# A change to a kernel

A Trainium2 kernel in raw Bass. Each change is traced through the code before it is run; then its result is given, and at the end why.

## The inputs

The reference program's inputs, by name, type and shape:

~~~text
x: float32 [2, 256, 512]
ctx_4096: float32 [2, 512, 512]
L0_attn_w_qkv: float32 [768, 512]
L0_attn_w_o: float32 [512, 512]
L0_xattn_x1_scale: float32 [1]
L0_xattn_x1_zp: float32 [1]
L0_xattn_x2_scale: float32 [1]
L0_xattn_x2_zp: float32 [1]
L0_ffn_W: float32 [512, 512]
L0_ffn_b: float32 [512]
L0_ffn_A: float32 [8, 512, 16]
L0_ffn_B: float32 [8, 16, 512]
L0_ffn_p_scores: float32 [8]
L1_attn_Wq: float32 [512, 512]
L1_attn_bq: float32 [512]
L1_attn_Wk: float32 [512, 512]
L1_attn_bk: float32 [512]
L1_attn_Wv: float32 [512, 512]
L1_attn_bv: float32 [512]
L1_attn_Wo: float32 [512, 512]
L1_attn_bo: float32 [512]
L1_xattn_Wq: float32 [1536, 512]
L1_xattn_Wk: float32 [384, 512]
L1_xattn_Wv: float32 [384, 512]
L1_xattn_Wo: float32 [512, 1536]
L1_ffn_W: float32 [512, 512]
L1_ffn_b: float32 [512]
L1_ffn_A: float32 [8, 16, 512]
L1_ffn_B: float32 [8, 512, 16]
L1_ffn_router_W: float32 [8, 512]
L1_ffn_router_b: float32 [8]
~~~

## The kernel

This version passes the check below. Parts that the changes do not touch are left out, as marked.

~~~python
from contextlib import ExitStack
import numpy as np
import concourse.bass as bass
from concourse import mybir
F32 = mybir.dt.float32
BF16 = mybir.dt.bfloat16
ALU = mybir.AluOpType
ACT = mybir.ActivationFunctionType
AX = mybir.AxisListType
P = 128
B, SEQ, D = 2, 256, 512
CTX = 512
T = B * SEQ
NT = T // P
TB = SEQ // P
DC = D // P
H, HD = 32, 16
KV0 = 8
XH, XKV, XD = 16, 4, 96
XG = XH // XKV
KEYS = CTX + SEQ
KT = KEYS // P
ER = 128
NE, RANK = 8, 16
GH = 4
NG = H // GH
HALF = H // 2
NGH = NG // 2
STK = 96
PARTS = 6
EPS = 1e-5
ROUND = 1.5 * 2.0 ** 23
QMAX = 255.0
MID = 128.0
Q_START, Q_END = 107, SEQ - 1
KB = 256
# ... lines 37 to 127 stand in the diff
    place = {}
    turn = {"R": 0, "AB": 0, "S": 0, "O": 0}
    seen = {}
    def take(name, slot):
# ... lines 132 to 135 left out
        lo, n = SLOTS[slot]
        waits = []
        for other, (olo, on) in SLOTS.items():
            if olo < lo + n and lo < olo + on and used[other] > seen.get((slot, other), 0):
                waits.append((other, used[other]))
# ... lines 141 to 143 left out
    for st in steps:
# ... lines 145 to 161 left out
        elif k in ("peakT", "values", "attnT", "out", "ctxsum", "quantT", "quantmm", "xT",
                   "ctxK", "ctxV", "latK", "latV", "xq"):
# ... lines 164 to 182 left out
                take(st + (i,), "O")
        elif k == "xout":
            take(st, "O")
# ... lines 186 to 192 stand in the diff
    place = plan_psum(steps)
    with ExitStack() as ctx:
        def sb(name, shape, dt=F32):
            return ctx.enter_context(nc.sbuf_tensor(name, shape, dt))
# ... lines 197 to 199 left out
        wts = sb("wts", [P, 52 * KB])
        def weight(at, width, chunks=DC):
            return wts[:, at * KB:at * KB + chunks * width].rearrange("p (c n) -> p c n", c=chunks)
# ... lines 203 to 216 stand in the diff
        qstack = att[:, 0:16 * KB].bitcast(BF16).rearrange("p (h t) -> p h t", h=H)
        kstack = att[:, 16 * KB:32 * KB].bitcast(BF16).rearrange("p (h t) -> p h t", h=H)
        qtok = att[:, 32 * KB:44 * KB].bitcast(BF16).rearrange("p (t h s d) -> p t h s d", t=TB, h=H, s=PARTS)
        ktok = att[:, 44 * KB:56 * KB].bitcast(BF16).rearrange("p (t h s d) -> p t h s d", t=TB, h=H, s=PARTS)
        expd = att[:, 56 * KB:68 * KB].rearrange("p (i n) -> p i n", i=2)
        outT = att[:, 68 * KB:76 * KB].rearrange("p (g t) -> p g t", g=NG)
# ... lines 223 to 230 stand in the diff
        qkf = tmp[:, 0:8 * KB].rearrange("p (i n) -> p i n", i=2)
# ... lines 232 to 250 stand in the diff
        tables = sb("tables", [P, 3 * P + H], BF16)
        identb, causalQ, causalK = (tables[:, i * P:(i + 1) * P] for i in range(3))
        pick = tables[0:STK, 3 * P:3 * P + H]
        onesb = sb("onesb", [P, P], BF16)
        rope = sb("rope", [P, TB, 2, HD])
        nmax = sb("nmax", [P, 2, TB, HALF])
# ... lines 257 to 263 stand in the diff
        powers = sb("powers", [P, 4])
        pexp = sb("pexp", [P, 1])
        xmax = sb("xmax", [P, 4])
        xnb = sb("xnb", [P, 4])
# ... lines 268 to 281 left out
        def arrived(eng, name):
            eng.wait_ge(landed[name], 16 * LANDS.get(name, 1))
# ... lines 284 to 287 left out
        ctx_scaled = sem("ctx_scaled")
        ctx_quant = sem("ctx_quant")
        part1_ready = sem("part1_ready")
        rest1_ready = sem("rest1_ready")
        part2_ready = sem("part2_ready")
        tok_ready = sem("tok_ready")
        npart_ready = sem("npart_ready")
        x_ready = sem("x_ready")
        xres_ready = sem("xres_ready")
        a1_ready = sem("a1_ready")
        rs_ready = sem("rs_ready")
        sq_ready = sem("sq_ready")
# ... lines 300 to 303 left out
        route_exp = sem("route_exp")
        route_ready = sem("route_ready")
        var_ready = sem("var_ready")
        rstd_ready = sem("rstd_ready")
        norms_ready = sem("norms_ready")
        stored = sem("stored")
        def region(name):
            lo, n = SLOTS[place[name][0]]
            return psum[:, lo * BANK:(lo + n) * BANK]
        def take(name):
            for other, n in place[name][2]:
                nc.tensor.wait_ge(free[other], n)
            return region(name)
        def give(ins, name):
            ins.then_inc(full[place[name][0]], 1)
        def filled(eng, name):
            eng.wait_ge(full[place[name][0]], place[name][1])
            return region(name)
        def release(ins, name):
            ins.then_inc(free[place[name][0]], 1)
        def released(eng, name):
            eng.wait_ge(free[place[name][0]], place[name][1])
        def stack_names(L, b, half):
            n = 1 if L == 0 else 2
            return [("stack", L, b, half, w, tl, i) for tl in range(TB) for w, c in (("q", 2), ("k", n))
                    for i in range(c)]
        def wait_xvalue(eng, u):
            if u % XG == XG - 1:
# ... lines 332 to 339 stand in the diff
            def w(dst, src, name):
                sp.dma_start(dst, src).then_inc(landed[name], 16)
            def chunks(name):
                return io[name].rearrange("(c p) n -> p c n", p=P)
            def row(name):
                return io[name].partition_broadcast(P)
# ... lines 346 to 353 left out
            w(ctxn, io["ctx"].rearrange("b (c p) n -> p b c n", p=P), "ctxn")
            w(x[:, :, :], io["x"].rearrange("(t p) n -> p t n", p=P), "x")
            w(wo0, chunks("wo0"), "wo0")
            w(wf0, chunks("wf0"), "wf0")
# ... lines 358 to 388 stand in the diff
                sp.dma_start(io["out"][t * P:(t + 1) * P, :], x[:, t, :]).then_inc(stored, 16)
            sp.wait_ge(stored, 16 * NT)
        @block.gpsimd
        def _(pool):
            chain = [0]
            def link(ins):
                chain[0] += 1
                ins.then_inc(pool_chain, 1)
                pool.wait_ge(pool_chain, chain[0])
            arrived(pool, "tables")
            nc.gpsimd.tensor_copy(tables[:, :], tables_f).then_inc(tables_ready, 1)
# ... lines 400 to 435 stand in the diff
            V = nc.vector
            def link(ins):
# ... lines 438 to 457 stand in the diff
            link(V.tensor_tensor(qs[:, 4:5], qs[:, 0:1], qs[:, 2:3], ALU.mult))
            link(V.tensor_scalar(qs[:, 5:6], qs[:, 1:2], -1.0, MID, ALU.mult, ALU.add))
            link(V.tensor_scalar(qs[:, 6:7], qs[:, 3:4], -1.0, MID, ALU.mult, ALU.add))
            link(V.tensor_tensor(qs[:, 5:6], qs[:, 5:6], qs[:, 4:5], ALU.mult))
            link(V.tensor_tensor(qs[:, 7:8], qs[:, 6:7], qs[:, 4:5], ALU.mult))
            link(V.tensor_scalar(qs[:, 6:7], qs[:, 6:7], float(CTX), None, ALU.mult))
            for st in steps:
                k = st[0]
                if k == "proj":
                    _, L, t = st
                    pi = L * NT + t
                    ps = filled(dve, st)
# ... lines 470 to 476 stand in the diff
                        nh = H + KV0
                        buf = tmp[:, 0:8 * KB]
                        src = ps[:, 0:nh * HD].rearrange("p (h d) -> p h d", h=nh)
                        rot = buf[:, 0:nh * HD]
                        crs = buf[:, nh * HD:2 * nh * HD]
                        crs_h = crs.rearrange("p (h d) -> p h d", h=nh)
                        cos, sin = rope[:, t % TB, 0, :], rope[:, t % TB, 1, :]
                        def over_heads(a):
                            return a.unsqueeze(1).broadcast_to([P, nh, a.shape[-1]])
                        V.tensor_tensor(rot.rearrange("p (h d) -> p h d", h=nh), src, over_heads(cos), ALU.mult)
                        V.tensor_tensor(crs_h[:, :, 0:8], src[:, :, 8:16], over_heads(sin[:, 0:8]), ALU.mult)
                        V.tensor_tensor(crs_h[:, :, 8:16], src[:, :, 0:8], over_heads(sin[:, 8:16]), ALU.mult)
                        if t == 0:
                            dve.wait_ge(cleared, 3)
                        link(V.tensor_copy(vaug[:, t, 0:KV0, 0:HD],
# ... lines 492 to 498 stand in the diff
                        qk = qkf[:, t % 2, :]
                        V.tensor_tensor(qk[:, 0:D], ps[:, 0:D], bq1, ALU.add)
                        V.tensor_tensor(qk[:, D:2 * D], ps[:, D:2 * D], bk1, ALU.add)
# ... lines 502 to 525 stand in the diff
                        for i in range(2):
                            name = st + ("q", tl, i)
                            ps = filled(dve, name)
                            h0 = half * HALF + i * 8
# ... lines 530 to 532 left out
                elif k == "peak":
                    _, L, b, g = st
                    half, j = divmod(g, NGH)
# ... lines 536 to 540 left out
                elif k == "peakT":
                    _, L, b, half = st
                    dve.wait_ge(free["A"], place[("peak", L, b, half * NGH + NGH - 1)][1])
# ... lines 544 to 550 left out
                    V.tensor_tensor(part[2], m, part[1], ALU.subtract).then_inc(npart_ready, 1)
# ... lines 552 to 555 left out
                elif k == "heads":
                    _, L, b = st
                    for tl in range(TB):
                        for half in range(2):
# ... lines 560 to 563 left out
                            ins = V.tensor_tensor(atok[:, tl, half * 256:(half + 1) * 256].rearrange("p (h d) -> p h d", h=HALF),
                                                  ps[:, :, 0:HD], rd.unsqueeze(2).broadcast_to([P, HALF, HD]), ALU.mult)
                            release(ins, name)
                elif k == "out":
                    _, L, t = st
# ... lines 569 to 582 stand in the diff
                    if t >= 2:
                        dve.wait_ge(rs_ready, t - 1)
                        filled(dve, ("quantT", t - 2))
                    V.tensor_scalar(a1[:, t % 2, :], v, ROUND + QMAX, ROUND + MID, ALU.min, ALU.subtract).then_inc(a1_ready, 1)
# ... lines 587 to 626 stand in the diff
                    ins = V.tensor_copy(qT[b][0:XD, h, :], ps[0:XD, 0:SEQ])
                    release(ins, st)
                elif k == "xscore":
# ... lines 630 to 635 left out
                    V.tensor_scalar(xnb[:, u % 4:u % 4 + 1], xmax[:, u % 4:u % 4 + 1], -float(XD) ** -0.5, None,
                                    ALU.mult).then_inc(xnb_ready, 1)
# ... lines 638 to 645 left out
                elif k == "xvalue":
                    _, t, h = st
                    if h % XG == XG - 1:
# ... lines 649 to 663 stand in the diff
                        arrived(dve, "route")
                    for t in range(TB * b, TB * b + TB):
                        released(dve, ("xT", 4, t))
                    link(V.reduce_sum(xbar[:, b, :], xT[:, :, b * SEQ + Q_START:b * SEQ + Q_END], AX.X))
                    V.tensor_scalar(xbar[:, b, :], xbar[:, b, :], 1.0 / (Q_END - Q_START), None,
                                    ALU.mult).then_inc(xbar_ready, 1)
# ... lines 670 to 679 left out
                    V.tensor_scalar(sm[:, 4:5], sm[:, 3:4], sm[:, 2:3], 2.0, ALU.mult, ALU.mult).then_inc(route_ready, 1)
        @block.scalar
        def _(act):
            A = nc.scalar
            def parts(dst, src, n, copies):
                return A.activation(dst, src.unsqueeze(2).broadcast_to([P, n, copies, HD]), ACT.Copy)
            for st in steps:
                k = st[0]
                if k == "proj":
                    _, L, t = st
                    pi = L * NT + t
                    tl = t % TB
                    nk = KV0 if L == 0 else H
                    qk = tmp[:, 0:8 * KB] if L == 0 else qkf[:, t % 2, :]
                    q = qk[:, 0:H * HD].rearrange("p (h d) -> p h d", h=H)
                    kk = qk[:, H * HD:(H + nk) * HD].rearrange("p (h d) -> p h d", h=nk)
                    released(act, st)
                    if t >= TB or L == 1:
                        lastb = ("stack", L, 0, 1) if t >= TB else ("stack", 0, 1, 1)
                        for nm in stack_names(*lastb[1:]):
                            filled(act, nm)
                    parts(qtok[:, tl, :, 0:3, :], q, H, 3).then_inc(part1_ready, 1)
# ... lines 702 to 707 stand in the diff
                    A.activation(ktok[:, tl, 0:nk, 1:5:3, :], kk.unsqueeze(2).broadcast_to([P, nk, 2, HD]),
                                 ACT.Copy).then_inc(part2_ready, 1)
                elif k == "stack":
                    _, L, b, half = st
# ... lines 712 to 731 left out
                elif k == "attnT":
                    _, L, t = st
                    ps = filled(act, st)
                    release(A.activation(attnT[:, t % TB, :, :], ps[:, 0:BANK].rearrange("p (c t) -> p c t", c=DC), ACT.Copy), st)
                elif k == "quant":
                    t = st[1]
# ... lines 738 to 744 stand in the diff
                    release(A.activation(a1T[:, t % 2, :, :], ps.bitcast(BF16)[:, 0:D].rearrange("p (c t) -> p c t", c=DC),
                                         ACT.Copy), st)
                elif k == "xT":
                    _, stage, t = st
# ... lines 749 to 751 left out
                elif k == "ffn":
# ... lines 753 to 755 left out
                        arrived(act, "scalars")
                        scale = pexp[:, 0:1]
                    else:
# ... lines 759 to 773 stand in the diff
                    ps = filled(act, st)
                    release(A.activation(kT[0:XD, kv, b * KEYS:b * KEYS + CTX], ps[0:XD, 0:CTX], ACT.Copy), st)
                elif k == "ctxV":
# ... lines 777 to 779 left out
                elif k == "latK":
                    kv = st[1]
# ... lines 782 to 814 left out
                elif k == "route":
# ... lines 816 to 818 left out
                    A.activation(r[:, NE:2 * NE], r[:, 0:NE], ACT.Exp, bias=r[:, 2 * NE:2 * NE + 1],
                                 accum_out=r[:, 2 * NE + 1:2 * NE + 2]).then_inc(route_exp, 1)
        @block.tensor
        def _(pe):
# ... lines 823 to 827 left out
            for st in steps:
# ... lines 829 to 849 left out
                elif k == "stack":
                    _, L, b, half = st
# ... lines 852 to 854 left out
                    for tl in range(TB):
                        pe.wait_ge(tok_ready, 2 * (L * NT + TB * b + tl + 1))
# ... lines 857 to 866 left out
                elif k in ("peak", "probs"):
# ... lines 868 to 875 left out
                    half = g // NGH
                    for j in range(GH):
                        h = g * GH + j
                        kv = h if L == 1 else h // (H // KV0)
                        if k == "peak":
                            for qt in range(TB):
                                n = (qt + 1) * P
                                lo = j * P if qt == 0 else BANK + j * 2 * P
# ... lines 884 to 886 left out
                        else:
                            for kt in range(TB):
                                n = SEQ - kt * P
                                lo = j * SEQ if kt == 0 else 2 * BANK + j * P
# ... lines 891 to 896 left out
                elif k == "peakT":
                    _, L, b, half = st
                    pe.wait_ge(npart_ready, (L * B + b) * 2 + half + 1)
# ... lines 900 to 903 left out
                elif k == "values":
# ... lines 905 to 908 left out
                    for kt in range(TB):
                        for j in range(GH):
                            h = g * GH + j
                            kv = h if L == 1 else h // (H // KV0)
                            n = SEQ - kt * P
                            lo = j * SEQ if kt == 0 else 2 * BANK + j * P
# ... lines 915 to 944 left out
                elif k == "ctxsum":
                    b = st[1]
                    pe.wait_ge(cleared, 1)
                    pe.wait_ge(ctx_quant, (b + 1) * DC)
                    give(product(take(st)[:, 0:D], [(onesb[:, :], q2[:, b, c, :]) for c in range(DC)]), st)
                elif k == "quantT":
                    t = st[1]
                    pe.wait_ge(a1_ready, t + 1)
# ... lines 953 to 960 left out
                elif k == "xT":
                    _, stage, t = st
                    pe.wait_ge(x_ready, x_count(stage, t))
                    ps = take(st)
                    for c in range(DC):
                        ins = nc.tensor.transpose(ps[:, c * P:(c + 1) * P], x[:, t, c * P:(c + 1) * P], identf[:, :])
# ... lines 967 to 972 stand in the diff
                        arrived(pe, "wa0" if L == 0 else "wa1")
                    released(pe, ("xT", 1 if L == 0 else 4, t))
                    xc = [xT[:, c, t * P:(t + 1) * P] for c in range(DC)]
# ... lines 976 to 989 left out
                elif k == "ctxK":
                    _, kv, b = st
# ... lines 992 to 996 left out
                elif k == "ctxV":
                    _, b, i = st
                    lo = b * CTX + i * P
                    give(product(take(st)[:, 0:XKV * XD], [(ctxT[:, c, lo:lo + P], wxv[:, c, :]) for c in range(DC)]), st)
                elif k == "latK":
                    kv = st[1]
# ... lines 1003 to 1014 left out
                elif k == "xscore":
                    _, t, h = st
                    b, tl, kv = t // TB, t % TB, h // XG
# ... lines 1018 to 1034 left out
                elif k == "xvalue":
# ... lines 1036 to 1038 left out
                    j, kv = h % XG, h // XG
# ... lines 1040 to 1046 left out
                    else:
                        ins.then_inc(xvalue_done, 1)
                elif k == "xheadsT":
# ... lines 1050 to 1056 stand in the diff
                        for c in range(4):
                            lo = (4 * i + c) * P
                            ins = nc.tensor.transpose(ps[:, c * P:(c + 1) * P], flat[:, lo:lo + P], identf[:, :])
# ... lines 1060 to 1119 left out
~~~

## The check

Each version is built for the chip and then run in the instruction-level simulator with its race detector on. The run must end, and the outputs must be finite and agree with the reference within bounds. A version can fail by a data race, a semaphore race, a deadlock, NaN or inf, wrong values, a read of memory that it has not written, or a refusal by the build. The simulator fills memory that was never written with NaN and refuses most reads of bytes that still belong to an earlier tile.

## Change 1, to the kernel above

~~~diff
--- before.py
+++ after.py
@@ -37,91 +37,93 @@
 SLOTS = {"A": (0, 3), "B": (3, 3), "R0": (6, 1), "R1": (7, 1),
          "S0": (0, 2), "S1": (3, 2), "O0": (2, 1), "O1": (5, 1), "PT": (6, 2)}
 BANK = 512
+def weave(main, filler):
+    out, done = [], 0
+    for i, st in enumerate(main):
+        out.append(st)
+        upto = (i + 1) * len(filler) // len(main)
+        out += filler[done:upto]
+        done = upto
+    return out
 def plan_steps():
-    s = []
-    def attention(L):
-        fin = []
-        def finish(b):
-            s.append(("heads", L, b))
-            out = []
-            for t in range(TB * b, TB * b + TB):
-                out += [("attnT", L, t), ("out", L, t)]
-            return out
-        s.extend([("proj", L, 0), ("proj", L, 1), ("stack", L, 0, 0), ("stack", L, 0, 1)])
-        s.extend(("peak", L, 0, g) for g in range(NGH))
-        s.append(("peakT", L, 0, 0))
-        s.extend([("proj", L, 2), ("proj", L, 3)])
-        if L == 0:
-            s.extend([("ctxsum", 0), ("ctxsum", 1)])
-        last = None
-        for n in range(4):
-            b, half = divmod(n, 2)
-            if n == 1:
-                s.append(("stack", L, 1, 0))
-            if n == 2:
-                s.append(("stack", L, 1, 1))
-            for j in range(NGH):
-                if n < 3:
-                    s.append(("peak", L, (n + 1) // 2, (n + 1) % 2 * NGH + j))
-                s.append(("probs", L, b, half * NGH + j))
-                if last:
-                    s.append(("values", L) + last)
-                last = (b, half * NGH + j)
-                if n == 2 and j == 0:
-                    fin = finish(0)
-                if fin and j % 2 == 1:
-                    s.append(fin.pop(0))
-            if n < 3:
-                s.append(("peakT", L, (n + 1) // 2, (n + 1) % 2))
-        s.append(("values", L) + last)
-        s.extend(fin)
-        return finish(1)
-    fin = attention(0)
-    s.extend([fin[0], ("quant", 0), fin[1], fin[2], ("quant", 1), fin[3]])
-    for t in range(NT):
-        if t + 2 < NT:
-            pass
-        s.append(("quantT", t))
-        s.append(("quantmm", t))
-        if t + 2 < NT:
-            s.append(("quant", t + 2))
-    for t in range(NT):
-        s.append(("xT", 1, t))
-        s.append(("ffn", 0, t))
-    for t in range(NT):
-        s.append(("xT", 2, t))
-    fin = attention(1)
-    s.append(fin[0])
-    s.append(fin[1])
-    s.append(fin[2])
-    s.append(fin[3])
-    for b in range(B):
-        s.extend(("ctxK", kv, b) for kv in range(XKV))
-        s.extend(("ctxV", b, i) for i in range(CTX // P))
-    for t in range(NT):
-        s.append(("xT", 3, t))
-    s.extend(("latK", kv) for kv in range(XKV))
-    s.extend(("latV", t) for t in range(NT))
-    for h in range(XH):
-        s.extend([("xq", h, 0), ("xq", h, 1)])
+    halves = [(L, b, half) for L in range(2) for b in range(B) for half in range(2)]
+    groups = {hf: [hf[:2] + (hf[2] * NGH + j,) for j in range(NGH)] for hf in halves}
+    last = []
+    def peaks(n):
+        return [("peak",) + g for g in groups[halves[n]]]
+    def work(n, peak=None):
+        out = []
+        for j, g in enumerate(groups[halves[n]]):
+            if peak is not None:
+                out.append(peaks(peak)[j])
+            out.append(("probs",) + g)
+            if last:
+                out.append(("values",) + last.pop())
+            last.append(g)
+        return out
+    def flush():
+        return [("values",) + last.pop()] if last else []
+    def project(L, ts):
+        out = []
+        for t in ts:
+            out.append(("proj", L, t))
+            if t != ts[0]:
+                out += [("split1", L, t - 1), ("split2", L, t - 1)]
+        return out + [("split1", L, ts[-1]), ("split2", L, ts[-1])]
+    def finish(L, b):
+        t0, t1 = TB * b, TB * b + 1
+        return [("heads", L, b), ("attnT", L, t0), ("attnT", L, t1), ("out", L, t0), ("out", L, t1),
+                ("norm", 3 * L, t0), ("norm", 3 * L, t1)]
+    def quantised(b):
+        t0, t1 = TB * b, TB * b + 1
+        return [("quant", t0), ("quant", t1), ("quantT", t0), ("quantT", t1), ("quantmm", t0), ("quantmm", t1),
+                ("norm", 1, t0), ("norm", 1, t1)]
+    def feed(b):
+        t0, t1 = TB * b, TB * b + 1
+        return [("xT", 1, t0), ("xT", 1, t1), ("ffn", 0, t0), ("ffn", 0, t1), ("gate", t0), ("gate", t1),
+                ("norm", 2, t0), ("norm", 2, t1), ("xT", 2, t0), ("xT", 2, t1)]
+    s = project(0, [0, 1]) + [("stack", 0, 0, 0), ("stack", 0, 0, 1)]
+    s += weave(peaks(0), project(0, [2, 3])) + [("peakT", 0, 0, 0)]
+    s += weave(work(0, 1), [("ctxq", b, c) for b in range(B) for c in range(DC)])
+    s += [("peakT", 0, 0, 1), ("stack", 0, 1, 0)]
+    s += weave(work(1, 2), [("ctxsum", 0), ("ctxsum", 1)])
+    s += flush() + [("peakT", 0, 1, 0), ("stack", 0, 1, 1)]
+    s += weave(work(2, 3), finish(0, 0) + quantised(0))
+    s += [("peakT", 0, 1, 1)]
+    s += weave(work(3) + flush(), feed(0) + project(1, [0, 1]))
+    s += [("stack", 1, 0, 0), ("stack", 1, 0, 1)]
+    s += weave(peaks(4), finish(0, 1)) + [("peakT", 1, 0, 0)]
+    s += weave(work(4, 5), quantised(1) + feed(1) + project(1, [2, 3]))
+    s += [("peakT", 1, 0, 1), ("stack", 1, 1, 0)]
+    s += work(5, 6) + flush() + [("peakT", 1, 1, 0), ("stack", 1, 1, 1)]
+    s += weave(work(6, 7), finish(1, 0) + [("xT", 3, 0), ("xT", 3, 1)])
+    s += [("peakT", 1, 1, 1)] + work(7) + flush()
+    s += weave([("xq", h, 0) for h in range(XH)], finish(1, 1))
+    s += weave([("ctxK", kv, b) for b in range(B) for kv in range(XKV)]
+               + [("ctxV", b, i) for b in range(B) for i in range(CTX // P)], [("xT", 3, 2), ("xT", 3, 3)])
+    s += [("latK", kv) for kv in range(XKV)] + [("latV", t) for t in range(NT)]
+    s += [("xq", h, 1) for h in range(XH)]
     units = [(t, h) for t in range(NT) for h in range(XH)]
-    s.append(("xscore",) + units[0])
-    tail = []
-    for i, (t, h) in enumerate(units):
+    s += [("xscore",) + units[0], ("xscore",) + units[1], ("xprobT",) + units[0]]
+    side = {}
+    for t in range(NT - 1):
+        side[(t + 1, XG)] = [("xheadsT", t)]
+        side[(t + 1, 2 * XG)] = [("xout", t)]
+        side[(t + 1, 3 * XG)] = [("norm", 4, t), ("xT", 4, t)]
+    side[(2, 3 * XG)] += [("route", 0)]
+    side[(3, 0)] = [("ffn", 1, 0)]
+    side[(3, 2)] = [("ffn", 1, 1)]
+    side[(3, 6)] = [("norm", 5, 0), ("norm", 5, 1)]
+    for i, u in enumerate(units):
+        if i + 2 < len(units):
+            s.append(("xscore",) + units[i + 2])
         if i + 1 < len(units):
-            s.append(("xscore",) + units[i + 1])
-        s.append(("xprobT", t, h))
-        if tail and h in (0, XG):
-            s.append(tail.pop(0))
-        s.append(("xvalue", t, h))
-        if h == XH - 1:
-            tail = [("xheadsT", t), ("xout", t)]
-    s.extend(tail)
-    for t in range(NT):
-        s.append(("xT", 4, t))
-        if t % TB == TB - 1:
-            s.append(("route", t // TB))
-            s.extend([("ffn", 1, t - 1), ("ffn", 1, t)])
+            s.append(("xprobT",) + units[i + 1])
+        s += side.get(u, [])
+        s.append(("xvalue",) + u)
+    t = NT - 1
+    s += [("xheadsT", t), ("xout", t), ("norm", 4, t), ("xT", 4, t), ("route", 1), ("ffn", 1, t - 1), ("ffn", 1, t),
+          ("norm", 5, t - 1), ("norm", 5, t)]
     return s
 def plan_psum(steps):
     used = dict.fromkeys(SLOTS, 0)
@@ -186,7 +188,7 @@
         elif k == "route":
             take(st, "R")
         else:
-            assert k == "quant", k
+            assert k in ("quant", "norm", "split1", "split2", "gate", "ctxq"), k
     return place
 def decoder_kernel(nc, io):
     steps = plan_steps()
@@ -203,14 +205,20 @@
         wqkv0 = weight(0, (H + 2 * KV0) * HD)
         wo0 = weight(12, D)
         ctxn = wts[:, 20 * KB:36 * KB].rearrange("p (b c n) -> p b c n", b=B, c=DC)
-        wq1, wk1, wv1, wo1 = weight(0, D), weight(8, D), weight(20, D), weight(28, D)
+        wq1, wk1, wv1, wo1 = weight(0, D), weight(20, D), weight(28, D), weight(12, D)
         wf0, wa0, wb0 = weight(36, D), weight(44, ER), wts[:, 46 * KB:48 * KB]
-        wxq, wxo = weight(0, XH * XD), weight(24, D, XH * XD // P)
-        wf1, wa1, wb1 = weight(0, D), weight(48, ER), wts[:, 50 * KB:52 * KB]
-        xprob = wts[:, 8 * KB:14 * KB].rearrange("p (i k) -> p i k", i=2)
-        xprobT = wts[:, 14 * KB:20 * KB].rearrange("p (i k) -> p i k", i=2)
+        a1 = wts[:, 48 * KB:50 * KB].bitcast(BF16).rearrange("p (i n) -> p i n", i=2)
+        a1T = wts[:, 50 * KB:52 * KB].bitcast(BF16).rearrange("p (i c t) -> p i c t", i=2, c=DC)
+        uT0 = wts[:, 8 * KB:9 * KB].rearrange("p (i t) -> p i t", i=2)
+        unused = wts[:, 9 * KB:12 * KB].bitcast(BF16).rearrange("p (i n) -> p i n", i=3)
+        wxq, wxo = weight(24, XH * XD), weight(0, D, XH * XD // P)
+        wf1, wa1, wb1 = weight(24, D), weight(48, ER), wts[:, 50 * KB:52 * KB]
+        xprob = wts[:, 32 * KB:38 * KB].rearrange("p (i k) -> p i k", i=2)
+        xprobT = wts[:, 38 * KB:44 * KB].rearrange("p (i k) -> p i k", i=2)
+        uT1 = wts[:, 44 * KB:45 * KB].rearrange("p (i t) -> p i t", i=2)
         wkv = sb("wkv", [P, 12 * KB])
         q2 = wkv[:, 0:8 * KB].bitcast(BF16).rearrange("p (b c n) -> p b c n", b=B, c=DC)
+        csum = wkv[:, 8 * KB:12 * KB].rearrange("p (b n) -> p b n", b=B)
         wxk = wkv[:, 0:6 * KB].rearrange("p (c n) -> p c n", c=DC)
         wxv = wkv[:, 6 * KB:12 * KB].rearrange("p (c n) -> p c n", c=DC)
         att = sb("att", [P, 76 * KB])
@@ -223,8 +231,8 @@
         ctxT = att[:, 0:16 * KB].rearrange("p (c n) -> p c n", c=DC)
         kT = att[:, 16 * KB:40 * KB].rearrange("p (k n) -> p k n", k=XKV)
         vx = att[:, 40 * KB:58 * KB].rearrange("p (i n) -> p i n", i=B * KT)
-        xhead = att[:, 58 * KB:64 * KB].rearrange("p (h d) -> p h d", h=XH)
-        xheadT = att[:, 64 * KB:70 * KB].rearrange("p (c t) -> p c t", c=XH * XD // P)
+        xhead = att[:, 58 * KB:70 * KB].rearrange("p (i h d) -> p i h d", i=2, h=XH)
+        xheadT = att[:, 70 * KB:76 * KB].rearrange("p (c t) -> p c t", c=XH * XD // P)
         vaug_r = sb("vaug", [P, 16 * KB])
         vaug = vaug_r[:, :].rearrange("p (t h d) -> p t h d", t=NT, h=H)
         tmp = sb("tmp", [P, 16 * KB])
@@ -232,19 +240,11 @@
         atok = tmp[:, 8 * KB:12 * KB].rearrange("p (i n) -> p i n", i=TB)
         attnT = tmp[:, 12 * KB:16 * KB].rearrange("p (i c t) -> p i c t", i=TB, c=DC)
         qT = [vaug_r[:, :].rearrange("p (h t) -> p h t", h=XH), tmp[:, :].rearrange("p (h t) -> p h t", h=XH)]
-        qv = tmp[:, 0:4 * KB].rearrange("p (i n) -> p i n", i=2)
-        a1 = tmp[:, 4 * KB:6 * KB].bitcast(BF16).rearrange("p (i n) -> p i n", i=2)
-        a1T = tmp[:, 6 * KB:8 * KB].bitcast(BF16).rearrange("p (i c t) -> p i c t", i=2, c=DC)
-        junk = att[:, 56 * KB:58 * KB]
-        zb = tmp[:, 0:4 * KB].rearrange("p (i n) -> p i n", i=2)
-        sq = tmp[:, 4 * KB:8 * KB].rearrange("p (i n) -> p i n", i=2)
-        uT = tmp[:, 10 * KB:11 * KB].rearrange("p (i t) -> p i t", i=2)
         x = sb("x", [P, NT, D])
         xT = sb("xT", [P, DC, T])
         bias = sb("bias", [P, 5, D])
         bf0, bq1, bk1, bv1, bo1 = (bias[:, i, :] for i in range(5))
         bf1 = bf0
-        csum = bias[:, 1:3, :]
         res = sb("res", [P, 2, D])
         identf = sb("identf", [P, P])
         tables_f = att[:, 56 * KB:56 * KB + 3 * P + H]
@@ -257,7 +257,7 @@
         npart = sb("npart", [P, 2, TB, STK], BF16)
         npartT = sb("npartT", [STK, 2, SEQ], BF16)
         rden = sb("rden", [P, 2, HALF])
-        stats = sb("stats", [P, 2, 16])
+        stats = sb("stats", [P, NT, 10])
         qs = sb("qs", [P, 10])
         rs = sb("rs", [P, NT, 2])
         nrm = sb("nrm", [P, 2, 8])
@@ -332,8 +332,17 @@
                 filled(eng, ("xvalue", u // XH, u % XH // XG))
             else:
                 eng.wait_ge(xvalue_done, u // XG * (XG - 1) + u % XG + 1)
+        def ranks(kinds):
+            return {st: n + 1 for n, st in enumerate(st for st in steps if kinds(st))}
+        norm_rank = ranks(lambda st: st[0] == "norm")
         def x_count(stage, t):
-            return stage * NT + t + 1
+            return norm_rank[("norm", stage, t)]
+        sums = {"quantmm": lambda st: 1, "gate": lambda st: 2, "xout": lambda st: 4, "out": lambda st: 3 * st[1],
+                "ffn": lambda st: 5}
+        def sums_residual(st):
+            return st[0] in sums and st[:2] != ("ffn", 0)
+        var_rank = {(sums[st[0]](st), st[-1]): n for st, n in ranks(sums_residual).items()}
+        xres_rank = ranks(lambda st: st[:2] in (("ffn", 0), ("xT", 2), ("xT", 4)))
         block = ctx.enter_context(nc.Block())
         @block.sync
         def _(sp):
@@ -358,31 +367,33 @@
             w(wa0, chunks("wa0"), "wa0")
             w(wb0, io["wb0"], "wa0")
             w(bf0, row("bf0"), "bf0")
-            sp.wait_ge(ctx_quant, B * DC)
-            w(wv1, chunks("wv1"), "wv1")
-            w(wo1, chunks("wo1"), "wo1")
-            w(bo1, row("bo1"), "bo1")
-            sp.wait_ge(x_ready, x_count(0, NT - 1))
-            w(wq1, chunks("wq1"), "wq1")
-            w(wk1, chunks("wk1"), "wk1")
-            sp.wait_ge(x_ready, x_count(1, NT - 1))
             for dst, name in ((bq1, "bq1"), (bk1, "bk1"), (bv1, "bv1")):
                 w(dst, row(name), "bq1")
+            w(bo1, row("bo1"), "bo1")
+            filled(sp, ("proj", 0, NT - 1))
+            w(wq1, chunks("wq1"), "wq1")
+            sp.wait_ge(ctx_quant, B * DC)
+            w(wk1, chunks("wk1"), "wk1")
+            w(wv1, chunks("wv1"), "wv1")
+            filled(sp, ("out", 0, NT - 1))
+            w(wo1, chunks("wo1"), "wo1")
+            sp.wait_ge(x_ready, x_count(1, NT - 1))
             w(wxk, chunks("wxk"), "wxk")
             w(wxv, chunks("wxv"), "wxk")
-            sp.wait_ge(x_ready, x_count(2, NT - 1))
-            w(bf1, row("bf1"), "bf1")
             w(wa1, chunks("wa1"), "wa1")
             w(wb1, io["wb1"], "wa1")
             w(rw[:, :, :], chunks("rw"), "route")
             w(rb[:, :], row("rb"), "route")
+            sp.wait_ge(x_ready, x_count(2, NT - 1))
+            w(bf1, row("bf1"), "bf1")
+            filled(sp, ("proj", 1, NT - 1))
+            w(wxq, chunks("wxq"), "wxq")
             filled(sp, ("probs", 1, B - 1, NG - 1))
             w(ctxT, chunks("ctxT"), "ctxT")
-            w(wxq, chunks("wxq"), "wxq")
-            sp.wait_ge(x_ready, x_count(3, NT - 1))
+            filled(sp, ("out", 1, NT - 1))
             w(wxo, chunks("wxo"), "wxo")
-            for b in range(B):
-                filled(sp, ("xq", XH - 1, b))
+            filled(sp, ("xq", XH - 1, 0))
+            filled(sp, ("xq", XH - 1, 1))
             w(wf1, chunks("wf1"), "wf1")
             for t in range(NT):
                 sp.wait_ge(x_ready, x_count(5, t))
@@ -400,36 +411,35 @@
             nc.gpsimd.memset(onesb[:, :], 1.0).then_inc(cleared, 1)
             nc.gpsimd.memset(npart[:, :, :, :], 0.0).then_inc(cleared, 1)
             nc.gpsimd.memset(vaug[:, :, :, HD:], 1.0).then_inc(cleared, 1)
-            for b in range(B):
-                for c in range(DC):
+            link(nc.gpsimd.memset(powers[:, 0:2], 0.5))
+            link(nc.gpsimd.memset(powers[:, 2:3], -0.5))
+            for st in steps:
+                k = st[0]
+                if k == "ctxq":
+                    _, b, c = st
                     pool.wait_ge(ctx_scaled, b * DC + c + 1)
                     v = ctxn[:, b, c, :]
                     link(nc.gpsimd.tensor_scalar(v, v, ROUND, 1.0, ALU.add, ALU.mult))
                     nc.gpsimd.tensor_scalar(q2[:, b, c, :], v, -(ROUND + MID), 1.0, ALU.add,
                                             ALU.mult).then_inc(ctx_quant, 1)
-            link(nc.gpsimd.memset(powers[:, 0:2], 0.5))
-            link(nc.gpsimd.memset(powers[:, 2:3], -0.5))
-            def rsqrt_variance(stage, t):
-                s = stats[:, t % 2, :]
-                pool.wait_ge(var_ready, x_count(stage, t))
-                nc.gpsimd.tensor_tensor(s[:, 9:10], s[:, 8:9], powers[:, 2:3], ALU.pow).then_inc(rstd_ready, 1)
-            for st in steps:
-                if st[0] == "ffn" and st[1] == 0:
+                elif k == "ffn" and st[1] == 0:
                     t = st[2]
                     released(pool, st + ("z",))
-                    nc.gpsimd.tensor_tensor(x[:, t, :], x[:, t, :], zb[:, t % 2, :], ALU.add).then_inc(xres_ready, 1)
+                    nc.gpsimd.tensor_tensor(x[:, t, :], x[:, t, :], res[:, t % 2, :], ALU.add).then_inc(xres_ready, 1)
                     pool.wait_ge(sq_ready, 2 * (t + 1))
                     nc.gpsimd.tensor_tensor(nrm[:, t % 2, 2:4], nrm[:, t % 2, 0:2], powers[:, 0:2],
                                             ALU.pow).then_inc(norms_ready, 1)
-                norms = {"out": 3 * st[1], "quantmm": 1, "ffn": 5 if st[1] else 2, "xout": 4}
-                if st[0] in norms:
-                    rsqrt_variance(norms[st[0]], st[-1])
-                if st[0] == "xT" and st[1] in (2, 4):
+                elif k == "xT" and st[1] in (2, 4):
                     arrived(pool, "bo1" if st[1] == 2 else "bf1")
                     filled(pool, st)
-                    pool.wait_ge(x_ready, x_count(st[1], st[2]))
                     nc.gpsimd.tensor_tensor(x[:, st[2], :], x[:, st[2], :], bo1 if st[1] == 2 else bf1,
                                             ALU.add).then_inc(xres_ready, 1)
+                if sums_residual(st):
+                    t = st[-1]
+                    n = var_rank[(sums[k](st), t)]
+                    pool.wait_ge(var_ready, n)
+                    nc.gpsimd.tensor_tensor(stats[:, t, 9:10], stats[:, t, 8:9], powers[:, 2:3],
+                                            ALU.pow).then_inc(rstd_ready, 1)
         @block.vector
         def _(dve):
             chain = [0]
@@ -438,20 +448,16 @@
                 chain[0] += 1
                 ins.then_inc(dve_chain, 1)
                 dve.wait_ge(dve_chain, chain[0])
-            def norm(stage, t, r):
-                s = stats[:, t % 2, :]
-                link(V.bn_stats(s[:, 0:6], r))
+            def variance(t):
+                s = stats[:, t, :]
+                link(V.bn_stats(s[:, 0:6], res[:, t % 2, :]))
                 link(V.bn_aggr(s[:, 6:8], s[:, 0:6]))
                 V.tensor_scalar(s[:, 8:9], s[:, 7:8], EPS, None, ALU.add).then_inc(var_ready, 1)
-                dve.wait_ge(rstd_ready, x_count(stage, t))
-                V.tensor_scalar(x[:, t, :], r, s[:, 6:7], s[:, 9:10], ALU.subtract, ALU.mult).then_inc(x_ready, 1)
-            def residual(name, stage, t):
+            def residual(name, t):
                 ps = filled(dve, name)
-                r = res[:, t % 2, :]
-                ins = V.tensor_tensor(r, ps[:, 0:D], x[:, t, :], ALU.add)
-                release(ins, name)
+                release(V.tensor_tensor(res[:, t % 2, :], ps[:, 0:D], x[:, t, :], ALU.add), name)
                 released(dve, name)
-                norm(stage, t, r)
+                variance(t)
             arrived(dve, "scalars")
             link(V.reciprocal(qs[:, 8:9], qs[:, 0:1]))
             link(V.reciprocal(qs[:, 9:10], qs[:, 2:3]))
@@ -470,7 +476,6 @@
                     if pi >= (1 if L == 0 else 2):
                         dve.wait_ge(part2_ready, 2 * (pi if L == 0 else pi - 1))
                         dve.wait_ge(tok_ready, 2 * (pi if L == 0 else pi - 1))
-                    nk = KV0 if L == 0 else H
                     if L == 0:
                         if t == 0:
                             arrived(dve, "consts")
@@ -492,7 +497,6 @@
                                            ps[:, nh * HD:(nh + KV0) * HD].rearrange("p (h d) -> p h d", h=KV0)))
                         release(V.tensor_tensor(rot, rot, crs, ALU.add), st)
                         released(dve, st)
-                        qk = rot
                     else:
                         if t == 0:
                             arrived(dve, "bq1")
@@ -502,24 +506,28 @@
                         release(V.tensor_tensor(vaug[:, t, :, 0:HD], ps[:, 2 * D:3 * D].rearrange("p (h d) -> p h d", h=H),
                                                 bv1.rearrange("p (h d) -> p h d", h=H), ALU.add), st)
                         released(dve, st)
-                    for i, (tok, n, lo) in enumerate(((qtok, H, 0), (ktok, nk, D))):
+                elif k in ("split1", "split2"):
+                    _, L, t = st
+                    pi = L * NT + t
+                    nk = KV0 if L == 0 else H
+                    qk = tmp[:, 0:8 * KB] if L == 0 else qkf[:, t % 2, :]
+                    for i, (tok, n, lo, second, third) in enumerate(((qtok, H, 0, 3, 5), (ktok, nk, D, 1, 2))):
                         v = qk[:, lo:lo + n * HD].rearrange("p (h d) -> p h d", h=n)
-                        dve.wait_ge(part1_ready, 2 * pi + i + 1)
-                        V.tensor_tensor(v, v, tok[:, t % TB, 0:n, 0, :], ALU.subtract).then_inc(rest1_ready, 1)
-                    for i, (tok, n, lo) in enumerate(((qtok, H, 0), (ktok, nk, D))):
-                        v = qk[:, lo:lo + n * HD].rearrange("p (h d) -> p h d", h=n)
-                        second = 3 if i == 0 else 1
-                        third = 5 if i == 0 else 2
-                        dve.wait_ge(part2_ready, 2 * pi + i + 1)
-                        V.tensor_tensor(tok[:, t % TB, 0:n, third, :], v, tok[:, t % TB, 0:n, second, :],
-                                        ALU.subtract).then_inc(tok_ready, 1)
-                    if L == 0 and t == 0:
+                        tok = tok[:, t % TB, 0:n]
+                        if k == "split1":
+                            dve.wait_ge(part1_ready, 2 * pi + i + 1)
+                            V.tensor_tensor(v, v, tok[:, :, 0, :], ALU.subtract).then_inc(rest1_ready, 1)
+                        else:
+                            dve.wait_ge(part2_ready, 2 * pi + i + 1)
+                            V.tensor_tensor(tok[:, :, third, :], v, tok[:, :, second, :],
+                                            ALU.subtract).then_inc(tok_ready, 1)
+                elif k == "ctxq":
+                    _, b, c = st
+                    if b == 0 and c == 0:
                         arrived(dve, "ctxn")
-                        for b in range(B):
-                            for c in range(DC):
-                                v = ctxn[:, b, c, :]
-                                link(V.tensor_scalar(v, v, qs[:, 9:10], qs[:, 3:4], ALU.mult, ALU.add))
-                                V.tensor_scalar(v, v, 0.0, QMAX, ALU.max, ALU.min).then_inc(ctx_scaled, 1)
+                    v = ctxn[:, b, c, :]
+                    link(V.tensor_scalar(v, v, qs[:, 9:10], qs[:, 3:4], ALU.mult, ALU.add))
+                    V.tensor_scalar(v, v, 0.0, QMAX, ALU.max, ALU.min).then_inc(ctx_scaled, 1)
                 elif k == "stack":
                     _, L, b, half = st
                     for tl in range(TB):
@@ -569,14 +577,19 @@
                     if L == 0 and t == 0:
                         arrived(dve, "x")
                     if L == 1:
-                        dve.wait_ge(xres_ready, NT + t + 1)
-                    residual(st, 3 * L, t)
+                        dve.wait_ge(xres_ready, xres_rank[("xT", 2, t)])
+                    residual(st, t)
+                elif k == "norm":
+                    _, stage, t = st
+                    dve.wait_ge(rstd_ready, var_rank[(stage, t)])
+                    V.tensor_scalar(x[:, t, :], res[:, t % 2, :], stats[:, t, 6:7], stats[:, t, 9:10],
+                                    ALU.subtract, ALU.mult).then_inc(x_ready, 1)
                 elif k == "ctxsum":
                     ps = filled(dve, st)
                     release(V.tensor_scalar(csum[:, st[1], :], ps[:, 0:D], qs[:, 6:7], qs[:, 5:6], ALU.add, ALU.mult), st)
                 elif k == "quant":
                     t = st[1]
-                    v = qv[:, t % 2, :]
+                    v = res[:, t % 2, :]
                     dve.wait_ge(x_ready, x_count(0, t))
                     link(V.tensor_scalar(v, x[:, t, :], qs[:, 8:9], qs[:, 1:2], ALU.mult, ALU.add))
                     link(V.tensor_scalar(v, v, 0.0, ROUND, ALU.max, ALU.add))
@@ -587,40 +600,40 @@
                 elif k == "quantmm":
                     t = st[1]
                     dve.wait_ge(rs_ready, t + 1)
+                    dve.wait_ge(a1_ready, t + 1)
                     link(V.tensor_scalar(rs[:, t, 1:2], rs[:, t, 0:1], qs[:, 7:8], None, ALU.mult))
                     ps = filled(dve, st)
                     r = res[:, t % 2, :]
                     release(V.scalar_tensor_tensor(r, ps[:, 0:D], qs[:, 4:5], csum[:, t // TB, :], ALU.mult, ALU.add), st)
                     released(dve, st)
                     link(V.scalar_tensor_tensor(r, x[:, t, :], rs[:, t, 1:2], r, ALU.add, ALU.add))
-                    norm(1, t, r)
+                    variance(t)
                 elif k == "ffn" and st[1] == 0:
                     t = st[2]
                     name = st + ("z",)
                     if t == 0:
                         arrived(dve, "bf0")
+                    dve.wait_ge(x_ready, x_count(1, t))
                     ps = filled(dve, name)
-                    if t >= 2:
-                        dve.wait_ge(sq_ready, 2 * (t - 1))
-                    ins = V.tensor_tensor(zb[:, t % 2, :], ps[:, 0:D], bf0, ALU.add)
-                    release(ins, name)
+                    release(V.tensor_tensor(res[:, t % 2, :], ps[:, 0:D], bf0, ALU.add), name)
+                elif k == "gate":
+                    t = st[1]
                     n = nrm[:, t % 2, :]
                     dve.wait_ge(norms_ready, t + 1)
                     link(V.tensor_scalar(n[:, 4:5], n[:, 3:4], 1e-6, None, ALU.add))
                     link(V.reciprocal(n[:, 5:6], n[:, 4:5]))
                     link(V.tensor_scalar(n[:, 7:8], n[:, 5:6], n[:, 2:3], 0.5, ALU.mult, ALU.mult))
                     link(V.tensor_scalar(n[:, 6:7], n[:, 7:8], 1.0, None, ALU.min))
-                    dve.wait_ge(xres_ready, t + 1)
-                    r = res[:, t % 2, :]
-                    name = st + ("m",)
-                    ps = region(name)
-                    release(V.scalar_tensor_tensor(r, ps[:, 0:D], n[:, 6:7], x[:, t, :], ALU.mult, ALU.add), name)
+                    dve.wait_ge(xres_ready, xres_rank[("ffn", 0, t)])
+                    name = ("ffn", 0, t, "m")
+                    release(V.scalar_tensor_tensor(res[:, t % 2, :], region(name)[:, 0:D], n[:, 6:7], x[:, t, :],
+                                                   ALU.mult, ALU.add), name)
                     released(dve, name)
-                    norm(2, t, r)
+                    variance(t)
                 elif k == "ffn":
                     t = st[2]
-                    dve.wait_ge(xres_ready, 2 * NT + t + 1)
-                    residual(st + ("z",), 5, t)
+                    dve.wait_ge(xres_ready, xres_rank[("xT", 4, t)])
+                    residual(st + ("z",), t)
                 elif k == "xq":
                     _, h, b = st
                     ps = filled(dve, st)
@@ -649,15 +662,15 @@
                         name = ("xvalue", t, h // XG)
                         ps = filled(dve, name)
                         link(V.reciprocal(xrden[:, :], xden[:, t, h - XG + 1:h + 1]))
-                        if t >= 1 and h < XG:
+                        if t >= 2 and h < XG:
                             for i in range(3):
-                                filled(dve, ("xheadsT", t - 1, i))
-                        ins = V.tensor_tensor(xhead[:, h - XG + 1:h + 1, :],
+                                filled(dve, ("xheadsT", t - 2, i))
+                        ins = V.tensor_tensor(xhead[:, t % 2, h - XG + 1:h + 1, :],
                                               ps[:, 0:XG * XD].rearrange("p (h d) -> p h d", h=XG),
                                               xrden[:, :].unsqueeze(2).broadcast_to([P, XG, XD]), ALU.mult)
                         release(ins, name)
                 elif k == "xout":
-                    residual(st, 4, st[1])
+                    residual(st, st[1])
                 elif k == "route":
                     b = st[1]
                     if b == 0:
@@ -702,6 +715,14 @@
                     k1 = A.activation(ktok[:, tl, 0:nk, 0, :], kk, ACT.Copy)
                     k1 = A.activation(ktok[:, tl, 0:nk, 3:6:2, :], kk.unsqueeze(2).broadcast_to([P, nk, 2, HD]), ACT.Copy)
                     k1.then_inc(part1_ready, 1)
+                elif k == "split1":
+                    _, L, t = st
+                    pi = L * NT + t
+                    tl = t % TB
+                    nk = KV0 if L == 0 else H
+                    qk = tmp[:, 0:8 * KB] if L == 0 else qkf[:, t % 2, :]
+                    q = qk[:, 0:H * HD].rearrange("p (h d) -> p h d", h=H)
+                    kk = qk[:, H * HD:(H + nk) * HD].rearrange("p (h d) -> p h d", h=nk)
                     act.wait_ge(rest1_ready, 2 * pi + 1)
                     parts(qtok[:, tl, :, 3:5, :], q, H, 2).then_inc(part2_ready, 1)
                     act.wait_ge(rest1_ready, 2 * pi + 2)
@@ -738,7 +759,7 @@
                     act.wait_ge(a1_ready, t + 1)
                     if t:
                         act.wait_ge(rs_ready, t)
-                    A.activation(junk, a1[:, t % 2, :], ACT.Copy, accum_out=rs[:, t, 0:1]).then_inc(rs_ready, 1)
+                    A.activation(unused[:, 0, :], a1[:, t % 2, :], ACT.Copy, accum_out=rs[:, t, 0:1]).then_inc(rs_ready, 1)
                 elif k == "quantT":
                     t = st[1]
                     ps = filled(act, st)
@@ -759,15 +780,16 @@
                         act.wait_ge(route_ready, t // TB + 1)
                         scale = rt[:, t // TB, 2 * NE + 4:2 * NE + 5]
                     ps = filled(act, name)
+                    uT = uT0 if L == 0 else uT1
                     release(A.activation(uT[:, t % 2, :], ps[:, 0:P], ACT.Copy, scale=scale), name)
                     if L == 0:
                         released(act, st + ("z",))
                         if t:
                             act.wait_ge(sq_ready, 2 * t)
-                        A.activation(sq[:, 0, :], zb[:, t % 2, :], ACT.Square,
+                        A.activation(unused[:, 1, :], res[:, t % 2, :], ACT.Square,
                                      accum_out=nrm[:, t % 2, 0:1]).then_inc(sq_ready, 1)
                         ps = filled(act, st + ("m",))
-                        A.activation(sq[:, 1, :], ps[:, 0:D], ACT.Square,
+                        A.activation(unused[:, 2, :], ps[:, 0:D], ACT.Square,
                                      accum_out=nrm[:, t % 2, 1:2]).then_inc(sq_ready, 1)
                 elif k == "ctxK":
                     _, kv, b = st
@@ -967,6 +989,7 @@
                     give(ins, st)
                 elif k == "ffn":
                     _, L, t = st
+                    uT = uT0 if L == 0 else uT1
                     wf, wa, wb = (wf0, wa0, wb0) if L == 0 else (wf1, wa1, wb1)
                     if t == 0:
                         arrived(pe, "wf0" if L == 0 else "wf1")
@@ -1050,7 +1073,7 @@
                     t = st[1]
                     for q in range(XKV):
                         released(pe, ("xvalue", t, q))
-                    flat = xhead.rearrange("p h d -> p (h d)")
+                    flat = xhead[:, t % 2].rearrange("p h d -> p (h d)")
                     for i in range(3):
                         name = st + (i,)
                         ps = take(name)
~~~

### Trace

1. Hunks in order.
 - Plan: `plan_steps` is rewritten around `weave`, `work`, `project`, `finish`, `quantised` and `feed`, with new steps `norm`, `split1`, `split2`, `gate`, `ctxq`. The planner's final assert accepts them, and they take no PSUM.
 - SBUF map: `wq1`/`wk1`/`wv1`/`wo1`, `wxq`, `wxo`, `wf1`, `xprob`, `xprobT`, `a1`, `a1T`, `uT0`, `uT1`, `unused` in `wts`; `csum` in `wkv`; `xhead` doubled in `att`; `qv`, `zb`, `sq`, `junk` removed; `stats` is `[P, NT, 10]`.
 - Ranks: `norm_rank`, `var_rank`, `xres_rank` replace fixed counts of `x_ready`, `var_ready`, `rstd_ready`, `xres_ready`.
 - SP: loads reordered, with new waits.
 - Pool: `ctxq`, residual adds and the variance power follow the steps.
 - Vector: `variance`, `residual`, `norm`, split steps, `ctxq`, `quant`, `gate`, `xhead` by `t % 2`.
 - Scalar: second half of the projection split moves to `split1`; `unused` takes discarded outputs; `uT` is chosen by layer.
 - Tensor: `uT` by layer, `xhead[:, t % 2]`.

2. Map sizes, in KiB per partition of `wts`. `wqkv0` has width 48*16 = 768, 4 chunks, 12 KiB: 0..12. `wxq` is 4*1536 floats = 24 KiB: 24..48. `wxo` is 12*512 floats = 24 KiB: 0..24. `unused` is 3 KiB, or 1536 bf16, as 3 x 512. `a1` 48..50 and `a1T` 50..52 share bytes with `wa1` and `wb1`. `xprob` 32..38, `xprobT` 38..44 and `uT1` 44..45 lie inside `wxq`. All views fit in 52.

3. Are the loads into shared bytes ordered? `wq1` (0..8) waits `filled(sp, ("proj", 0, NT - 1))`, behind the last read of `wqkv0`. `wk1`, `wv1` (20..36) wait `ctx_quant` 8, behind the last read of `ctxn`. `wo1` waits `out(0,3)`, the last reader of `wo0`. `wa1` waits `x_ready` at the rank of `norm(1,3)`, which follows `quantmm(3)` and so the reads of `a1T`. `wxq` waits `proj(1,3)`, issued on TensorE after the last layer-0 `ffn`; the Trainium skill's TensorE page states that MATMULs start and complete in program order. These close.

4. Do the ranks match? `variance` runs on Vector in `out`, `quantmm`, `gate`, `xout`, `ffn 1`, exactly the kinds in `sums_residual`; Pool walks the same list, so the k-th `var_ready` meets the k-th `rstd_ready`. `norm` waits `var_rank[(stage, t)]`: `out` gives 0 or 3, `gate` 2, `xout` 4, `ffn` 5. These keys all exist.

5. Is `res` overwritten before its readers? In `gate` Vector waits `xres_ready` (Pool's add read `res`) and `norms_ready`, behind `sq_ready`, which covers the Square reads. `quant` writes `res` after its wait for `x_ready` at the rank of `norm(0, t)`, which has then read it, and `quantmm` waits `a1_ready`. Closed.

6. The projection split. `project(0, [0, 1])` by hand: t=0 appends `proj 0`; t=1 appends `proj 1`, then `split1 0`, `split2 0`; the return adds `split1 1`, `split2 1`. The list is proj 0, proj 1, split1 0, split2 0, split1 1, split2 1. The layer-0 buffer is single: `buf = tmp[:, 0:8 * KB]` for every t. Does anything keep proj 1 from overwriting proj 0's values before split 0 uses them?

7. The guard is the kept text in Vector's `proj`: `if pi >= (1 if L == 0 else 2):` then `dve.wait_ge(part2_ready, 2 * (pi if L == 0 else pi - 1))` and the same for `tok_ready`. At L=0, t=0, pi=0, nothing is waited. At t=1, pi=1, Vector waits `part2_ready >= 2` and `tok_ready >= 2`. So overwriting is prevented; can the counts arrive?

8. Sources of `part2_ready`: Scalar's two increments, now under `k == "split1"`, after `act.wait_ge(rest1_ready, 2 * pi + 1)` and `2 * pi + 2`. `rest1_ready` is incremented only by Vector's `split1`. Source of `tok_ready`: Vector's `split2` alone. In Vector's stream, `split1 0` and `split2 0` stand after `proj 1`. When Vector reaches `proj 1`, `rest1_ready` = 0, `part2_ready` = 0, `tok_ready` = 0. Vector waits for 2; Scalar can supply it only after Vector's `split1 0`, which is behind the wait. The `tok_ready` wait asks for increments from Vector's own later instructions. That is a closed cycle.

9. Was it closed before the change? The old `proj` branch ran the subtracts inside the same step, so before `proj 1` Vector had issued `tok_ready` twice for pi=0 and Scalar's `part2_ready` came inside its own `proj 0`. The new order moves the producers behind the wait. For layer 1 the wait is `2 * (pi - 1)`: at pi=5 it asks for 8, met by pi 0..3, then at pi=6 for 10, met by split of pi=4 and earlier. Only layer 0 is caught, at its second projection.

10. Could anything else let Vector proceed? Only increments of these two semaphores could; the printed lines hold no other incrementer, and every later `stack` needs `tok_ready`, so TensorE stalls as well.

11. Other places, briefly. `gate` keeps `m` of `ffn(0, t0)` in PSUM across `ffn(0, t1)`; the slots of `u`, `z`, `m` are planned in left-out lines, so no conclusion. `xheadsT(t)` sits at `(t+1, XG)`, between head groups, and `xhead` has two halves with a wait on `xheadsT(t - 2)`: closed. `ffn(1,1)` at `(3, 2)` falls inside a head group, with its slot also in left-out lines.

12. Weighing: the cycle at Vector's `proj(0, 1)` is met on every schedule, near the start, before the residual, quantised and cross-attention rewrites run. Possible faults in left-out planning lines come later. The forecast is a hang at the second layer-0 projection.

Verdict before the run: it deadlocks (chance of passing: 3 in 100).

### Result

The version deadlocked.

~~~text
DeadlockException: Deadlock detected!
simulate(): machine quiescent with 63 timeline(s) still parked — deadlock:
  core 0 I-120: parked on SemWait { wait: SyncWait { sync_type: semaphore, id: 147, ant_name: Some("ctx_scaled"), wait_mode: sem_ge_imm, wait_value: Some(1), wait_reg: None }, receive_overhead_ns: 35 }
  core 0 I-1711: parked on SemWait { wait: SyncWait { sync_type: semaphore, id: 109, ant_name: Some("psum_A_free"), wait_mode: sem_ge_imm, wait_value: Some(1), wait_reg: None }, receive_overhead_ns: 8 }
[cut]
~~~

## Trying a fix

Steps 6 to 9 found it. I-120, parked on `ctx_scaled` for 1, is Pool starved by the stalled Vector; the message is cut. Layer 0 needs each split before the next `proj`. `feed` likewise puts `gate`, which releases `m`, behind the next `ffn`; two rotating slots would likely deadlock.

~~~diff
--- before.py
+++ after.py
@@ -68,6 +68,10 @@
         for t in ts:
             out.append(("proj", L, t))
-            if t != ts[0]:
+            if L == 0:
+                out += [("split1", L, t), ("split2", L, t)]
+            elif t != ts[0]:
                 out += [("split1", L, t - 1), ("split2", L, t - 1)]
+        if L == 0:
+            return out
         return out + [("split1", L, ts[-1]), ("split2", L, ts[-1])]
     def finish(L, b):
@@ -81,5 +85,5 @@
     def feed(b):
         t0, t1 = TB * b, TB * b + 1
-        return [("xT", 1, t0), ("xT", 1, t1), ("ffn", 0, t0), ("ffn", 0, t1), ("gate", t0), ("gate", t1),
+        return [("xT", 1, t0), ("xT", 1, t1), ("ffn", 0, t0), ("gate", t0), ("ffn", 0, t1), ("gate", t1),
                 ("norm", 2, t0), ("norm", 2, t1), ("xT", 2, t0), ("xT", 2, t1)]
     s = project(0, [0, 1]) + [("stack", 0, 0, 0), ("stack", 0, 0, 1)]
~~~

Before layer-0 `proj` number pi, both splits of every earlier tile are issued, so both counts reach 2 * pi; layer 1 keeps its delayed splits and two buffers. Each `gate` now releases `m` before Vector waits for the next `ffn`. Ranks are derived from the new list, and no SBUF space is added. The remaining risk is a hidden fault in the slots or waits of the left-out lines, above all in cross-attention with two scores ahead. Chance of passing: 62 in 100.

The patched version passed the check.

The pass confirms the cycle in the layer-0 plan and its cure, in the simulator and not on a chip. "Layer 0 needs each split before the next `proj`" holds only for the single buffer: two of 640 floats with one `crs` take 1920 of 2048. The patch gives up layer 0's delayed splits. The `gate` hunk guessed at left-out slots, adds order, and was not tested alone.

## Why change 1 failed

The deciding rule is in the code: an in-order stream cannot pass a wait on its own later increment. The earlier kernel was protected because the subtracts ran inside the same `proj` step, before the next tile's wait. The Trainium skill's page on debugging hangs names unsatisfiable waits as a cause of hangs, so a chip would hang too (not run).

The trace in hindsight. The forecast was right. Steps 7 and 8 decided it, on printed lines.

Step 9 is false in "Only layer 0 is caught, at its second projection": `project(0, [2, 3])` has the same cycle at proj 3, pi=3. It waits for 6 while only pi 0 and 1 have been split, giving 4. It stayed hidden behind the first stop, and the patched version mends both. The layer-1 counts, 8 at pi=5 and 10 at pi=6, are correct.

Step 11's doubts rest on left-out slot lines. The patched version passed with `ffn(1,1)` still at `(3, 2)`, so that place does not stop it. It moved `gate` ahead of the next `ffn`, so its run does not test `m` of `ffn(0, t0)` held across `ffn(0, t1)`.

To carry over. When work is moved out of a step into a later one, check every wait in the steps now between: its count must not need an increment that the waiting engine's own stream brings about only later, directly or through another engine. Where a single buffer is guarded by that wait, either the work stays ahead of the wait, or the buffer needs a second copy and the wait a count that asks for one tile less, as `pi - 1` does in layer 1.
